# A change to a kernel

A Trainium2 kernel in raw Bass. Each change is traced through the code before it is run; then its result is given, and at the end why.

## The inputs

From the reference program:

~~~python
kernel_name = 'mk_seq_preln_d2_jaxref_r8_c1ba9e'
~~~

The reference program's inputs, by name, type and shape:

~~~text
L0_attn_x: float32 [4, 1024, 128]
L0_attn_W_in: float32 [128, 512]
L0_attn_conv_w: float32 [256, 1, 4]
L0_attn_conv_b: float32 [256]
L0_attn_W_x: float32 [256, 96]
L0_attn_W_dt: float32 [64, 256]
L0_attn_b_dt: float32 [256]
L0_attn_A_log: float32 [256, 16]
L0_attn_D: float32 [256]
L0_attn_W_out: float32 [256, 128]
L0_ffn_ln_g: float32 [128]
L0_ffn_ln_b: float32 [128]
L0_ffn_router_w: float32 [128, 8]
L0_ffn_eg: float32 [8, 128]
L0_ffn_eb: float32 [8, 128]
L0_ffn_W1: float32 [8, 128, 512]
L0_ffn_b1: float32 [8, 512]
L0_ffn_W2: float32 [8, 128, 512]
L0_ffn_b2: float32 [8, 512]
L0_ffn_Wo: float32 [8, 512, 128]
L0_ffn_bo: float32 [8, 128]
L1_attn_Wq: float32 [128, 128]
L1_attn_bq: float32 [128]
L1_attn_Wk: float32 [128, 128]
L1_attn_bk: float32 [128]
L1_attn_Wv: float32 [128, 128]
L1_attn_bv: float32 [128]
L1_attn_Wo: float32 [128, 128]
L1_attn_bo: float32 [128]
L1_attn_dist_emb: float32 [73, 8]
L1_ffn_shared_gate: float32 [128, 352]
L1_ffn_shared_up: float32 [128, 352]
L1_ffn_shared_down: float32 [352, 128]
L1_ffn_routed_gate: float32 [7, 128, 352]
L1_ffn_routed_up: float32 [7, 128, 352]
L1_ffn_routed_down: float32 [7, 352, 128]
L1_ffn_Wr: float32 [128, 7]
L1_ffn_routing_bias: float32 [7]
~~~

## The kernel

This version passes the check below. Parts that the changes do not touch are left out, as marked.

~~~python
from contextlib import ExitStack
import concourse.bass as bass
from concourse import mybir
P = 128
F32 = mybir.dt.float32
BF16 = mybir.dt.bfloat16
U32 = mybir.dt.uint32
I32 = mybir.dt.int32
ALU = mybir.AluOpType
ACT = mybir.ActivationFunctionType
AX = mybir.AxisListType.X
ds = bass.ds
# ... lines 13 to 114 left out
                        variance(c - 1)
                    if c >= 2:
                        finish(c - 2)
                variance(NC - 1)
                finish(NC - 2)
                finish(NC - 1)
                dve.wait_ge(s["normed"], NC)
                if after is not None:
                    after.fold(dve)
            @block.gpsimd
            def _(pool):
                if update is not None:
                    update.gather(pool)
                    return
                if after is not None:
                    after.scatter(pool, s["normed"], CT)
                    return
                for c in range(NC):
                    pool.wait_ge(s["averaged"], c + 1)
                    pool.tensor_tensor(out[:, tiles(c), :], src[:, tiles(c), :], wide(mean, c),
                                       ALU.subtract).then_inc(s["centred"], 1)
            @block.scalar
            def _(act):
                def root(c):
                    act.wait_ge(s["spread"], c + 1)
                    if c == 0:
                        act.wait_ge(s["epsed"], 1)
                    nc.scalar.activation(rstd[:, tiles(c)], var[:, tiles(c)], ACT.Sqrt, scale=var_scale / D,
                                         bias=eps[:, 0:1]).then_inc(s["rooted"], 1)
                for c in range(NC):
                    act.wait_ge(s["centred"], c + 1)
                    nc.scalar.activation(sq[:, c % 2, :, :], out[:, tiles(c), :], ACT.Square).then_inc(s["squared"], 1)
                    if c >= 1:
                        root(c - 1)
                root(NC - 1)
                if outT is not None:
                    for g in range(T // 4):
                        act.wait_ge(s["turned"], g + 1)
                        nc.scalar.activation(outT[:, 4 * P * g:4 * P * (g + 1)], tp[:, g % 4, :, :],
                                             ACT.Copy).then_inc(s["copied"], 1)
            if after is not None:
                @block.tensor
                def _(pe):
                    after.spread_bias(pe)
            if outT is not None:
                @block.tensor
                def _(pe):
                    for g in range(T // 4):
                        if g % (CT // 4) == 0:
                            pe.wait_ge(s["normed"], g // (CT // 4) + 1)
                        if g >= 4:
                            pe.wait_ge(s["copied"], g - 3)
                        for j in range(4):
                            last = pe.transpose(tp[:, g % 4, j, :], out[:, 4 * g + j, :], ident[:, :])
                        last.then_inc(s["turned"], 1)
                        if router is not None and g:
                            pe.wait_ge(s["copied"], g)
                            router.multiply(pe, outT, range(4 * g - 4, 4 * g))
                    if router is not None:
                        pe.wait_ge(s["copied"], T // 4)
                        router.multiply(pe, outT, range(T - 4, T))
class MambaWeights:
    def __init__(self, room, W_in, conv_w, W_x, W_dt, A_log, W_out):
        (DM, DI2), (R, DI), self.loads = W_in.shape, W_dt.shape, 9
        self.bdt_row = room.sb("bdt_row", [1, DI])
        C = DI // P
        self.win, self.wx = room.sb("win", [P, DI2]), room.sb("wx", [P, C, W_x.shape[1]])
        self.wdt, self.wout = room.sb("wdt", [R, DI]), room.sb("wout", [P, C, DM])
        self.cw, self.cb = room.sb("cw", [P, C, conv_w.shape[2]]), room.sb("cb", [P, C])
        self.A, self.D = room.sb("A", [P, C, A_log.shape[1]]), room.sb("D", [P, C])
        self.loaded = room.sem("weights_in")
    def load(self, nc, queue, W_in, conv_w, conv_b, W_x, W_dt, b_dt, A_log, D, W_out):
        for dst, src in ((self.win[:, :], W_in), (self.wx[:, :, :], W_x.rearrange("(c p) m -> p c m", p=P)),
                         (self.wdt[:, :], W_dt), (self.wout[:, :, :], W_out.rearrange("(c p) m -> p c m", p=P)),
                         (self.cw[:, :, :], conv_w.rearrange("(c p) o k -> p c (o k)", p=P)),
                         (self.cb[:, :], conv_b.rearrange("(c p) -> p c", p=P)),
                         (self.bdt_row[:, :], b_dt.rearrange("(o c) -> o c", o=1)),
                         (self.A[:, :, :], A_log.rearrange("(c p) n -> p c n", p=P)),
                         (self.D[:, :], D.rearrange("(c p) -> p c", p=P))):
            with nc.allow_non_contiguous_dma(reason="a few small vectors"):
# ... lines 195 to 203 stand in the diff
        self.units, self.span = units, range(-self.NS, self.NS * (units + 1) + 2)
        self.total = self.NS * units
        self.by_pool = [t % self.NS in by_pool for t in range(self.total)]
        self.pool_place, self.own_place = {}, {}
        for t in range(self.total):
            place = self.pool_place if self.by_pool[t] else self.own_place
            place[t] = len(place)
        self.pool_strides, self.own_strides = list(self.pool_place), list(self.own_place)
        self.use, self.emptied, self.by = {}, {}, []
        counts = {"act": 0, "dve": 0}
        for t in self.span:
            for kind, at, engine, _ in self.USES:
                unit = self.unit(kind, t - at)
                if unit is not None:
                    counts[engine] += 1
                    self.use[kind, unit], self.emptied[kind, unit] = len(self.use), (engine, counts[engine])
                    self.by.append((engine, counts[engine]))
    def unit(self, kind, t):
        unit = t // self.NS + (-1 if kind in self.FINISH else 1)
        return unit if t % self.NS == 0 and 0 <= unit < self.units else None
    def filled_at(self, t):
        return [(k, self.unit(k, t - at)) for k, at, _, _ in self.USES if self.unit(k, t - at) is not None]
    def emptied_at(self, t, engine):
        return [(k, self.unit(k, t - at)) for k, _, e, at in self.USES
                if e == engine and self.unit(k, t - at) is not None]
def mamba(nc, X, XN, XT, ident, weights):
    win, wx, wdt, wout, cw, cb = weights.win, weights.wx, weights.wdt, weights.wout, weights.cw, weights.cb
    Aneg, Dv = weights.A, weights.D
    NS, R, TAPS, DM = Aneg.shape[2], wdt.shape[0], cw.shape[2], wout.shape[2]
    DI = wdt.shape[1]
    C, W, TILES = DI // P, 512, 4
    HALVES = 2
    plan = Strides(XT.shape[1] // W, (1, 4, 7, 10, 13))
    total, NC, NB, NH, NK, NU = plan.total, 6, 2, 4, 4, 3
    hc = XN[:, :, :].rearrange("p (r c a) d -> p r c (a d)", r=NK, c=C)
    rows_dram = nc.dram_tensor("mamba_bc", (2, 2 * NS, W), F32, kind="Internal").ap()
    with Room(nc, "mb") as room:
        sb = room.sb
        ones, diag, wconv = sb("ones", [P, P]), sb("diag", [P, C, TAPS, P]), sb("wconv", [P, TAPS, DI])
        Ddiag = sb("Ddiag", [P, C, P])
        pre, act_in = sb("pre", [P, 4, W]), sb("act_in", [P, 2, 4, W])
        rows, BT = sb("rows", [R + 2 * NS, 2, W]), sb("BT", [P, 2, TILES, NS])
        delta, u, uT = sb("delta", [P, 2, C, W]), sb("u", [P, 2, C, W]), sb("uT", [P, 2, TILES, DI])
        ub, decay, pdrive = sb("ub", [P, NU, TILES, DI]), sb("decay", [P, NU, C, W]), sb("pdrive", [P, NB, C, W])
        h, carry, one = sb("h", [P, NH, C, W]), sb("carry", [P, NS, C]), sb("one", [1, W])
        Crep, Brep = sb("Crep", [P, NC, W]), sb("Brep", [P, NB, W])
        soft = pre[:, 0:C, :]
        yg, ygT = sb("yg", [P, TILES, DI]), sb("ygT", [P, C, W])
        Y, SL, G = room.ps("Y", [P, TILES, DI]), room.ps("SL", [P, 4, W]), room.ps("G", [P, 2, W])
        names = ("consts", "setup", "r_ok", "wide", "wconv_ok", "g_ok", "act_free", "dve_free", "silu_ok", "abs_ok", "soft_exp", "soft_ok",
                 "u_ok", "ub_ok", "drive_ok", "decay_ok", "pdrive_ok", "scan_ok", "carry_ok",
                 "hc_ok", "sum_ok", "gate_ok", "rows_out")
        s = {n: room.sem(n) for n in names}
        c_in, b_in = [room.sem(f"c_in{k}") for k in range(NC)], [room.sem(f"b_in{k}") for k in range(NB)]
        def xc(v, c):
            return act_in[:, v % 2, c, :]
        def sz(v):
            return act_in[:, v % 2, C:, :].rearrange("p a (b d) -> p (a b) d", d=DI)
        def token(v):
            return v * W
        def slot(t, c):
            return SL[:, (2 * t + c) % 4, :]
        def bank(kind, v):
            return G[:, plan.use[kind, v] % 2, :]
        freed = {"act": s["act_free"], "dve": s["dve_free"]}
        def emptied(kind, v):
            engine, count = plan.emptied[kind, v]
            return freed[engine], count
        with nc.Block() as block:
            @block.gpsimd
            def _(pool):
                pool.memset(ones[:, :], 1.0).then_inc(s["consts"], 1)
                pool.memset(one[:, :], 1.0).then_inc(s["consts"], 1)
                pool.wait_ge(weights.loaded, 16 * weights.loads)
                for c in range(C):
                    for k in range(TAPS):
                        pool.tensor_scalar(diag[:, c, k, :], ident[:, :], cw[:, c, k:k + 1], None,
                                           ALU.mult).then_inc(s["consts"], 1)
                def drive(t):
                    v, k = t // NS, plan.pool_place[t]
                    pool.wait_ge(s["u_ok"], v + 1)
                    pool.wait_ge(b_in[k % NB], 16 * (k // NB + 1))
                    if k >= NB:
                        pool.wait_ge(s["scan_ok"], 2 * plan.pool_strides[k - NB] + 2)
                    pool.tensor_tensor(pdrive[:, k % NB, :, :], u[:, v % 2, :, :],
                                       Brep[:, k % NB:k % NB + 1, :].broadcast_to([P, C, W]),
                                       ALU.mult).then_inc(s["pdrive_ok"], 1)
                def read_out(t):
                    pool.wait_ge(s["scan_ok"], 2 * t + 2)
                    pool.wait_ge(c_in[t % NC], 16 * (t // NC + 1))
                    if t >= NK:
                        pool.wait_ge(s["sum_ok"], t - NK + 1)
                    pool.tensor_tensor(hc[:, t % NK, :, :], h[:, t % NH, :, :],
                                       Crep[:, t % NC:t % NC + 1, :].broadcast_to([P, C, W]),
                                       ALU.mult).then_inc(s["hc_ok"], 1)
                for t in range(-2, total):
                    if t + 2 < total and plan.by_pool[t + 2]:
                        drive(t + 2)
                    if t >= 0:
                        read_out(t)
            @block.sync
            def _(sp):
                for t in range(total):
                    v = t // NS
                    if t % NS == 0:
                        sp.wait_ge(*emptied("dbl", v))
                        if v >= 2:
                            sp.wait_ge(s["hc_ok"], (v - 1) * NS)
                            sp.wait_ge(s["pdrive_ok"], (v - 1) * (len(plan.pool_place) // plan.units))
                        sp.dma_start(rows_dram[v % 2], rows[R:, v % 2, :]).then_inc(s["rows_out"], 16)
                        sp.wait_ge(s["rows_out"], 16 * (v + 1))
                    if plan.by_pool[t]:
                        k = plan.pool_place[t]
                        if k >= NB:
                            sp.wait_ge(s["pdrive_ok"], k - NB + 1)
                        sp.dma_start(Brep[:, k % NB, :], rows_dram[v % 2, t % NS:t % NS + 1, :].broadcast_to([P, W])
                                     ).then_inc(b_in[k % NB], 16)
                    if t >= NC:
                        sp.wait_ge(s["hc_ok"], t - NC + 1)
                    sp.dma_start(Crep[:, t % NC, :], rows_dram[v % 2, NS + t % NS:NS + t % NS + 1, :].broadcast_to([P, W])
                                 ).then_inc(c_in[t % NC], 16)
                for k in range(NC):
                    sp.wait_ge(c_in[k], 16 * len(range(k, total, NC)))
            @block.scalar
            def _(act):
                act.wait_ge(weights.loaded, 16 * weights.loads)
                nc.scalar.activation(Aneg[:, :, :], Aneg[:, :, :], ACT.Exp).then_inc(s["r_ok"], 1)
                def take(kind, v):
                    act.wait_ge(s["g_ok"], plan.use[kind, v] + 1)
                    if kind in ("conv0", "conv1"):
                        c = int(kind[-1])
                        if v:
                            act.wait_ge(*emptied("dt1", v - 1))
# ... lines 337 to 359 stand in the diff
                        act.wait_ge(s["gate_ok"], v - 1)
                        act.wait_ge(s["u_ok"], v - 1)
                    nc.scalar.activation(act_in[:, v % 2, :, :], pre[:, :, :], ACT.Silu).then_inc(s["silu_ok"], 1)
                def softplus(v):
                    act.wait_ge(s["g_ok"], plan.use["dt1", v] + 1)
                    act.wait_ge(s["silu_ok"], v + 1)
                    for c in range(C):
                        nc.scalar.activation(soft[:, c, :], bank(f"dt{c}", v), ACT.Abs).then_inc(s["abs_ok"], 1)
                    act.wait_ge(s["abs_ok"], (v + 1) * C)
                    nc.scalar.activation(soft, soft, ACT.Exp, scale=-1.0).then_inc(s["soft_exp"], 1)
                    act.wait_ge(s["soft_exp"], v + 1)
                    nc.scalar.activation(soft, soft, ACT.Ln, bias=1.0).then_inc(s["soft_ok"], 1)
                def weigh_u(t):
                    v, k = t // NS, plan.own_place[t]
                    act.wait_ge(*emptied("ut1", v))
                    act.wait_ge(*emptied("bt", v))
                    if k >= NU:
                        act.wait_ge(s["drive_ok"], (k - NU + 1) * C)
                    for a in range(TILES):
                        last = nc.scalar.activation(ub[:, k % NU, a, :], uT[:, v % 2, a, :], ACT.Identity,
                                                    scale=BT[:, v % 2, a, t % NS:t % NS + 1])
                    last.then_inc(s["ub_ok"], 1)
                def decays(t):
                    v, n = t // NS, t % NS
                    act.wait_ge(*emptied("dt1", v))
                    for c in range(C):
                        if plan.by_pool[t]:
                            if 2 * t + c >= 4:
                                act.wait_ge(s["scan_ok"], 2 * t + c - 3)
                            out = slot(t, c)
                        else:
                            k = plan.own_place[t]
                            if k >= NU:
                                act.wait_ge(s["scan_ok"], 2 * plan.own_strides[k - NU] + c + 1)
                            out = decay[:, k % NU, c, :]
                        nc.scalar.activation(out, delta[:, v % 2, c, :], ACT.Exp, scale=Aneg[:, c, n:n + 1]
                                             ).then_inc(s["decay_ok"], 1)
                act.wait_ge(s["setup"], 1)
                for t in plan.span:
                    if 0 <= t + 1 < total and not plan.by_pool[t + 1]:
                        weigh_u(t + 1)
                    if 0 <= t < total:
                        decays(t)
                    for kind, v in plan.emptied_at(t, "act"):
                        take(kind, v)
                    v = plan.unit("silu", t - 5)
                    if v is not None:
                        silu(v)
                    v = plan.unit("softplus", t - 9)
                    if v is not None:
                        softplus(v)
            @block.vector
            def _(dve):
                step = Steps(dve, s["setup"])
                dve.wait_ge(s["r_ok"], 1)
                step(dve.tensor_scalar(Aneg[:, :, :], Aneg[:, :, :], -1.0, None, ALU.mult))
                for c in range(C):
                    step(dve.tensor_scalar(Ddiag[:, c, :], ident[:, :], Dv[:, c:c + 1], None, ALU.mult))
                dve.wait_ge(s["wide"], 1)
                for k in range(0, TAPS, 2):
                    dve.tensor_tensor(wconv[:, k:k + 2, :], Y[:, k:k + 2, :],
                                      win[:, 0:DI].rearrange("p (o d) -> p o d", o=1).broadcast_to([P, 2, DI]),
                                      ALU.mult).then_inc(s["wconv_ok"], 1)
                def inputs(v):
                    if v >= 2:
                        dve.wait_ge(s["decay_ok"], 2 * NS * (v - 1))
                    dve.wait_ge(s["soft_ok"], v + 1)
                    for c in range(C):
                        dve.scalar_tensor_tensor(out=delta[:, v % 2, c, :], in0=bank(f"dt{c}", v), scalar=0.0,
                                                 in1=soft[:, c, :], op0=ALU.max, op1=ALU.add).then_inc(s["dve_free"], 1)
                    dve.wait_ge(*emptied("dt1", v))
                    dve.wait_ge(s["silu_ok"], v + 1)
                    if v >= 2:
                        dve.wait_ge(s["g_ok"], plan.use["ut1", v - 2] + 1)
                        dve.wait_ge(s["pdrive_ok"], (v - 1) * (len(plan.pool_place) // plan.units))
                    dve.tensor_tensor(u[:, v % 2, :, :], delta[:, v % 2, :, :], act_in[:, v % 2, 0:C, :],
                                      ALU.mult).then_inc(s["u_ok"], 1)
                def turned_inputs(v):
                    if v >= 2:
                        dve.wait_ge(s["ub_ok"], (v - 1) * (len(plan.own_place) // plan.units))
                    for k in range(2):
                        dve.wait_ge(s["g_ok"], plan.use[f"ut{k}", v] + 1)
                        dve.tensor_copy(uT[:, v % 2, 2 * k:2 * k + 2, :], bank(f"ut{k}", v).rearrange(
                            "p (a d) -> p a d", d=DI)).then_inc(s["dve_free"], 1)
                def gate(v):
                    dve.wait_ge(s["sum_ok"], (v + 1) * NS)
                    if v:
                        dve.wait_ge(s["g_ok"], plan.use["y1", v - 1] + 1)
                    dve.tensor_tensor(yg[:, :, :], Y[:, :, :], sz(v), ALU.mult).then_inc(s["gate_ok"], 1)
                def add_to_stream(v):
                    dve.wait_ge(s["g_ok"], plan.use["out", v] + 1)
# ... lines 451 to 456 stand in the diff
                        dve.wait_ge(s["hc_ok"], t - NH + 1)
                        done = (t - NH) // (2 * NS) * NS + min((t - NH) % (2 * NS) + 1, NS)
                        dve.wait_ge(s["carry_ok"], done)
                    for c in range(C):
                        dve.wait_ge(s["decay_ok"], 2 * t + c + 1)
                        if plan.by_pool[t]:
                            k = plan.pool_place[t]
                            dve.wait_ge(s["pdrive_ok"], k + 1)
                            a, b = slot(t, c), pdrive[:, k % NB, c, :]
                        else:
                            k = plan.own_place[t]
                            dve.wait_ge(s["drive_ok"], C * k + c + 1)
                            a, b = decay[:, k % NU, c, :], slot(t, c)
                        if v % HALVES:
                            dve.wait_ge(s["carry_ok"], v // 2 * NS + n + 1)
                            first = carry[:, n, c:c + 1]
                        else:
                            first = 0.0
                        dve.tensor_tensor_scan(h[:, t % NH, c, :], a, b, first, ALU.mult, ALU.add
                                               ).then_inc(s["scan_ok"], 1)
                def keep_state(t):
                    n = t % NS
                    dve.wait_ge(s["scan_ok"], 2 * t + 2)
                    if t >= 2 * NS:
                        dve.wait_ge(s["scan_ok"], 2 * (t - NS) + 2)
                    dve.tensor_reduce(carry[:, n, :], h[:, t % NH, :, W - 1:W], AX, ALU.max).then_inc(s["carry_ok"], 1)
                for t in plan.span:
                    if 0 <= t < total:
                        scan(t)
                    if 1 <= t <= total and (t - 1) // NS % HALVES == 0:
                        keep_state(t - 1)
                    v = plan.unit("gate", t - 2)
                    if v is not None:
                        gate(v)
                    v = plan.unit("inputs", t - 10)
                    if v is not None:
                        inputs(v)
# ... lines 494 to 499 stand in the diff
                dve.wait_ge(s["dve_free"], sum(engine == "dve" for engine, _ in plan.by))
            @block.tensor
            def _(pe):
                pe.wait_ge(s["consts"], 2 + C * TAPS)
                for k in range(TAPS):
                    for c in range(C):
                        last = pe.matmul(Y[:, k, c * P:(c + 1) * P], ones[:, :], diag[:, c, k, :], start=True,
                                         stop=True, skip_group_check=True)
                last.then_inc(s["wide"], 1)
                pe.wait_ge(s["wconv_ok"], TAPS // 2)
                pe.wait_ge(s["setup"], 1 + C)
                def convolve(v, c, taps):
                    at, first = token(v), v % HALVES == 0
                    for k in taps:
                        back = TAPS - 1 - k
                        lo = back if first else 0
                        last = pe.matmul(bank(f"conv{c}", v)[:, lo:], wconv[:, k, c * P:(c + 1) * P], XT[:, at - back + lo:at - back + W],
                                         start=(back == 0), stop=(k == 0), skip_group_check=True)
                    return last
                def fill(kind, v):
                    n = plan.use[kind, v]
                    out = bank(kind, v)
                    if n >= 2:
                        engine, count = plan.by[n - 2]
                        pe.wait_ge(freed[engine], count)
                    if kind in ("conv0", "conv1"):
                        convolve(v, int(kind[-1]), (3, 2))
                        return
                    if kind in ("z0", "z1"):
                        for a in range(2):
                            at = token(v) + (2 * int(kind[-1]) + a) * P
                            last = pe.matmul(out[:, a * DI:(a + 1) * DI], XT[:, at:at + P], win[:, DI:], start=True,
                                             stop=True, skip_group_check=True)
                    elif kind == "dbl":
                        pe.wait_ge(s["silu_ok"], v + 1)
                        for c in range(C):
                            last = pe.matmul(out[0:R + 2 * NS, :], wx[:, c, :], xc(v, c), start=(c == 0), stop=(c == C - 1))
                    elif kind == "bt":
                        for a in range(TILES):
                            for c in range(C):
                                last = pe.matmul(out[:, a * NS:(a + 1) * NS], xc(v, c)[:, a * P:(a + 1) * P],
                                                 wx[:, c, R:R + NS], start=(c == 0), stop=(c == C - 1),
                                                 skip_group_check=True)
                    elif kind in ("dt0", "dt1"):
                        c = int(kind[-1])
                        pe.wait_ge(*emptied("dbl", v))
                        pe.matmul(out, wdt[:, c * P:(c + 1) * P], rows[0:R, v % 2, :], start=True, stop=False)
                        last = pe.matmul(out, weights.bdt_row[:, c * P:(c + 1) * P], one[:, :], start=False, stop=True)
                    elif kind in ("ut0", "ut1"):
                        pe.wait_ge(s["u_ok"], v + 1)
                        for a in range(2):
                            tile = 2 * int(kind[-1]) + a
                            for c in range(C):
                                last = pe.transpose(out[:, a * DI + c * P:a * DI + (c + 1) * P],
                                                    u[:, v % 2, c, tile * P:(tile + 1) * P], ident[:, :])
                    elif kind in ("y0", "y1"):
                        c = int(kind[-1])
                        pe.wait_ge(s["gate_ok"], v + 1)
                        for a in range(TILES):
                            last = pe.transpose(out[:, a * P:(a + 1) * P], yg[:, a, c * P:(c + 1) * P], ident[:, :])
                    else:
                        pe.wait_ge(*emptied("y1", v))
                        for a in range(TILES):
                            for c in range(C):
                                last = pe.matmul(out[:, a * DM:(a + 1) * DM], ygT[:, c, a * P:(a + 1) * P], wout[:, c, :],
                                                 start=(c == 0), stop=(c == C - 1), skip_group_check=True)
                    last.then_inc(s["g_ok"], 1)
                def start_sums(v):
                    pe.wait_ge(s["silu_ok"], v + 1)
                    if v:
                        pe.wait_ge(s["gate_ok"], v)
                    for a in range(TILES):
                        for c in range(C):
                            pe.matmul(Y[:, a, c * P:(c + 1) * P], xc(v, c)[:, a * P:(a + 1) * P], Ddiag[:, c, :],
                                      start=(a % 2 == 0 and c == 0), stop=False, skip_group_check=True)
                def drives(t):
                    k = plan.own_place[t]
                    pe.wait_ge(s["ub_ok"], k + 1)
                    for c in range(C):
                        if 2 * t + c >= 4:
# ... lines 580 to 592 left out
                for t in plan.span:
                    if 0 <= t < total and not plan.by_pool[t]:
                        drives(t)
                    for c in range(C):
                        v = plan.unit("prepare", t - 3 * c - 1)
                        if v is not None:
                            convolve(v, c, (1, 0)).then_inc(s["g_ok"], 1)
                    for kind, v in plan.filled_at(t):
                        fill(kind, v)
                    unit, n = t // NS, t % NS
                    if n == 3 and 0 <= unit < plan.units:
                        start_sums(unit)
# ... lines 605 to 629 left out
        before, ones = sb("before", [P, P]), sb("ones", [P, P])
# ... lines 631 to 871 left out
def experts_ln(nc, Zs, Os, tile_expert, ident, experts):
# ... lines 873 to 877 left out
    with Room(nc, "e0") as room:
# ... lines 879 to 885 left out
        names = ("x_in0", "x_in1", "x_turned", "xT_ok", "A_ok", "B_ok",
                 "t2_ok", "clip_ok", "silu_ok", "t1_ok", "h_ok", "h_turned", "hT_ok", "O_ok", "o_add", "o_ok",
# ... lines 888 to 891 left out
        with nc.Block() as block:
# ... lines 893 to 953 left out
            def _(act):
# ... lines 955 to 961 left out
                def silu(T, q):
                    act.wait_ge(s["clip_ok"], T + 1)
                    nc.scalar.activation(sl[:, q, :], t2[:, q, :], ACT.Silu).then_inc(s["silu_ok"], 1)
# ... lines 965 to 981 left out
            def _(pool):
                with pool.Fori(0, NT // 2) as j:
                    for q in range(2):
                        T = j * 2 + q
                        pool.wait_ge(s["silu_ok"], T + 1)
# ... lines 987 to 1070 left out
def experts_swiglu(nc, buffer, Os, tile_expert, ident, experts, rows, slot, lead_copied):
# ... lines 1072 to 1075 left out
    with Room(nc, "e1") as room:
# ... lines 1077 to 1082 left out
        names = ("sent", "x_in0", "x_in1", "x_turned", "xT_ok", "A_ok", "B_ok", "silu_ok", "h_ok", "h_turned",
# ... lines 1084 to 1086 left out
        with nc.Block() as block:
# ... lines 1088 to 1155 left out
            def _(act):
# ... lines 1157 to 1163 left out
                def silu(T, q):
                    act.wait_ge(s["A_ok"], T + 1)
                    nc.scalar.activation(sl[:, q, :], A[:, q, 0:H], ACT.Silu).then_inc(s["silu_ok"], 1)
# ... lines 1167 to 1196 left out
            def _(dve):
                def gate_up(T, q):
                    dve.wait_ge(s["silu_ok"], T + 1)
# ... lines 1200 to 1427 left out
        S, T, AC = room.ps("S", [P, 2, 2, 512]), room.ps("T", [P, 3, 512]), room.ps("AC", [P, 512])
# ... lines 1429 to 1777 left out
~~~

## The check

Each version is built for the chip and then run in the instruction-level simulator with its race detector on. The run must end, and the outputs must be finite and agree with the reference within bounds. A version can fail by a data race, a semaphore race, a deadlock, NaN or inf, wrong values, a read of memory that it has not written, or a refusal by the build. The simulator fills memory that was never written with NaN and refuses most reads of bytes that still belong to an earlier tile.

## Change 1, to the kernel above

~~~diff
--- before.py
+++ after.py
@@ -195,9 +195,9 @@
                 queue.dma_start(dst, src).then_inc(self.loaded, 16)
 class Strides:
     NS, TOKENS = 16, 512
-    USES = (("conv0", 0, "act", 2), ("z0", 1, "act", 2), ("conv1", 3, "act", 5), ("z1", 4, "act", 5),
+    USES = (("conv0", 0, "act", 2), ("z0", 1, "dve", 2), ("conv1", 3, "act", 5), ("z1", 4, "dve", 5),
             ("dbl", 6, "act", 7), ("bt", 6, "act", 7), ("dt0", 8, "dve", 10), ("dt1", 8, "dve", 10),
-            ("ut0", 11, "dve", 12), ("ut1", 11, "dve", 12), ("y0", 13, "act", 14), ("y1", 13, "act", 14),
+            ("ut0", 11, "dve", 12), ("ut1", 11, "dve", 12), ("y0", 13, "dve", 14), ("y1", 13, "dve", 14),
             ("out", 15, "dve", 16))
     FINISH = ("y0", "y1", "out", "gate")
     def __init__(self, units, by_pool):
@@ -337,23 +337,14 @@
                             act.wait_ge(s["silu_ok"], v)
                         nc.scalar.activation(pre[:, c, :], bank(kind, v), ACT.Identity, bias=cb[:, c:c + 1]
                                              ).then_inc(s["act_free"], 1)
-                    elif kind in ("z0", "z1"):
-                        if v:
-                            act.wait_ge(s["silu_ok"], v)
-                        nc.scalar.copy(pre[:, C + int(kind[-1]), :], bank(kind, v)).then_inc(s["act_free"], 1)
                     elif kind == "dbl":
                         if v >= 2:
                             act.wait_ge(s["rows_out"], 16 * (v - 1))
                             act.wait_ge(s["g_ok"], plan.use["dt1", v - 2] + 1)
                         nc.scalar.copy(rows[:, v % 2, :], bank(kind, v)[0:R + 2 * NS, :]).then_inc(s["act_free"], 1)
-                    elif kind == "bt":
+                    else:
                         nc.scalar.copy(BT[:, v % 2, :, :], bank(kind, v)[:, 0:TILES * NS].rearrange(
                             "p (a n) -> p a n", n=NS)).then_inc(s["act_free"], 1)
-                    else:
-                        c = int(kind[-1])
-                        if v:
-                            act.wait_ge(s["g_ok"], plan.use["out", v - 1] + 1)
-                        nc.scalar.copy(ygT[:, c, :], bank(kind, v)).then_inc(s["act_free"], 1)
                 def silu(v):
                     act.wait_ge(*emptied("z1", v))
                     if v >= 2:
@@ -451,6 +442,18 @@
                     xs = X[:, TILES * v:TILES * (v + 1), :]
                     dve.tensor_tensor(xs, xs, bank("out", v).rearrange("p (a d) -> p a d", d=DM), ALU.add
                                       ).then_inc(s["dve_free"], 1)
+                def take(kind, v):
+                    c = int(kind[-1])
+                    dve.wait_ge(s["g_ok"], plan.use[kind, v] + 1)
+                    if kind in ("z0", "z1"):
+                        if v:
+                            dve.wait_ge(s["silu_ok"], v)
+                        out = pre[:, C + c, :]
+                    else:
+                        if v:
+                            dve.wait_ge(s["g_ok"], plan.use["out", v - 1] + 1)
+                        out = ygT[:, c, :]
+                    dve.tensor_copy(out, bank(kind, v)).then_inc(s["dve_free"], 1)
                 def scan(t):
                     v, n = t // NS, t % NS
                     if t >= NH:
@@ -494,6 +497,9 @@
                     v = plan.unit("turned_inputs", t - 12)
                     if v is not None:
                         turned_inputs(v)
+                    for kind, v in plan.emptied_at(t, "dve"):
+                        if kind in ("z0", "z1", "y0", "y1"):
+                            take(kind, v)
                     v = plan.unit("out", t - 16)
                     if v is not None:
                         add_to_stream(v)
~~~

### Trace

1. The hunks in order.
 - `USES`: z0, z1, y0, y1 change emptying engine from "act" to "dve". This moves `plan.emptied`, `plan.by` and all counts on `act_free` and `dve_free`.
 - ACT `take`: the z branch goes (write of `pre[:, C + c, :]`, wait `silu_ok >= v`), `bt` becomes the `else`, and the y branch goes (write of `ygT`, wait on `g_ok` of out v-1).
 - DVE `take`: new `tensor_copy` from G to `pre[:, 2:4, :]` or `ygT`, incrementing `dve_free`.
 - DVE loop: calls `take` after `turned_inputs` and before `add_to_stream`.

2. Counts. NS is 16. Prepare kinds of unit v are filled at t = 16(v-1)+at, and finish kinds at 16(v+1)+at. Unit 0 gives uses conv0=0, z0=1, conv1=2, z1=3, dbl=4, bt=5, dt0=6, dt1=7, ut0=8, ut1=9. ACT counts are conv0=1, conv1=2, dbl=3, bt=4. DVE counts are z0=1, z1=2, dt0=3, dt1=4, ut0=5, ut1=6. Issue order on DVE in a period is z0 at n=2, z1 at 5, `inputs` at 10, `turned_inputs` at 12, y at 14, and out at 16, which is n=0 of the next period, before z0 at 2. That is also fill order, so each threshold names the right increment. ACT empties at 2, 5, 7, 7 and agrees too. The final `dve_free` wait is computed from `plan.by` and follows the change.

3. Do the new operands suit the engine? `bank(kind, v)` is [P, 512] fp32 in PSUM and both destinations are [P, 512] fp32 in SBUF. VectorE may read PSUM and write SBUF. For z, `c` is 0 or 1, so `C + c` is 2 or 3 with C=2 (`xc` and `sz` use two halves of a four-row `act_in`). In bounds. `ACT.take` now sees only conv0, conv1, dbl and bt, so the bare `else` catches bt alone.

4. Could PE refill a bank that DVE is still reading? `fill` waits `freed[engine], count` from `plan.by[n - 2]`. z1 (n=3, bank 1) waits `dve_free >= 1`, the z0 copy. bt (n=5) waits `dve_free >= 2`. conv1 (n=2) waits `act_free >= 1`. Each bank is refilled only after its own emptier, and ACT and DVE read different banks at n=2. No collision in G.

5. WAR on `pre[:, 2:4]`: the previous silu reads it on ACT. The new code keeps `dve.wait_ge(s["silu_ok"], v)`. For v=1 it needs silu(0) complete. Closed. Softplus writes only `soft = pre[:, 0:C, :]`, disjoint from the z rows.

6. `ygT`: the readers are the out matmuls on PE. DVE waits for `g_ok` past out v-1 before rewriting, and that increment is on the last matmul, matmuls completing in program order. In the other direction `fill("out")` waits `emptied("y1", v)`, now a DVE count that follows y0's. Closed. `yg` is still protected by `gate`'s wait on `g_ok` of y1 v-1, which is not touched.

7. Deadlock? At start PE does conv0's first taps at t=-16 and finishes them at -15, then z0 at -15. DVE reaches z0 at t=-14 and waits `g_ok >= 2`, available. PE z1 at t=-12 waits the z0 copy. ACT silu(0) at -11 waits `dve_free >= 2`, and DVE issues that at its own t=-11.
 In steady state at n=5, DVE runs `scan(t)` first, which needs `decays(t)`. ACT issues `decays(t)` before `take` and `silu` in the same trip. At n=2 `gate` precedes the z0 copy and waits for `sum_ok`. The sum lines are left out, but `start_sums` at n=3 already waits for that gate, ahead of PE's z1 fill at n=4. At n=14 the y copies need only PE's n=13 fill, and out at n=15 needs those copies. No cycle appears in the printed lines.

8. The waits that went with the removed ACT branches. `silu(v)` begins with `act.wait_ge(*emptied("z1", v))` and reads the whole of `pre[:, :, :]`. Before the change this was `act_free >= 4` for v=0, counting conv0, z0, conv1 and z1, so it also waited for both ACT writes of `pre[:, 0:2]`. Now it is `dve_free >= 2`. Who orders conv0 and conv1, still written by ACT, before silu's read?

9. conv0: the z1 copy on DVE waits `g_ok >= 4`. PE reached z1 only after its conv1 fill, which waits `act_free >= 1`, conv0's increment. conv0 is therefore covered transitively.

10. conv1: its ACT write waits `g_ok >= 3` and increments `act_free` to 2. z1's fill waits `plan.by[1]`, which is ("dve", 1), the z0 copy. Nothing on PE before z1's `g_ok` waits `act_free >= 2`; the first that does is dbl (n=4 waits by[2]), and dbl itself waits `silu_ok >= v + 1`. So `dve_free >= 2` says nothing about conv1's activation.
 On ACT at t=-11 the sequence is `take("conv1", 0)` writing `pre[:, 1, :]`, then `silu(0)` reading `pre[:, 0:4, :]`. `silu` has no other wait at v=0.

11. Does the ACT queue itself order it? ACT is strict FIFO in issue, but the Trainium skill's VectorE page warns that same-engine read-after-write is not made safe that way: it measured stale reads on DVE and for a ScalarE accumulator output used as the next op's scale, and says AWS's compiler treats such pairs as needing a semaphore. Its ScalarE page says back-to-back ACTIVATEs overlap by about 93 ns. The code around obeys this: `softplus` waits `abs_ok` and `soft_exp` between its own ACT steps. conv1 to silu is exactly such a pair, adjacent, with no completion wait.

12. Does a later unit escape? For v=1, z1's fill still waits z0's DVE count. For v=2 silu adds `gate_ok >= 1` and `u_ok >= 1`, both of unit 0. Neither covers conv1 of unit v. The gap is there in every unit.

13. Other users of the removed ordering: `weigh_u` waits `emptied("bt", v)`, still an ACT count after BT's copy; `dt0` waits `emptied("dbl", v)`, also ACT; SP does likewise. The conv takes for v≥1 wait `silu_ok >= v` and `emptied("dt1", v - 1)`, so their WAR remains closed. These hold.

14. Weighing: banks, counts, `ygT` and progress all hold. One fault remains, certain on every schedule since no chain of semaphores joins the two: ACT's write of `pre[:, 1, :]` by conv1 and ACT's silu read of it. The forecast is that the race detector reports it at `silu(0)`. The simulated values could be right, so a data race is the expected first failure; the chance left for a pass is that the detector treats ACT program order as enough.

Verdict before the run: it fails with a data race (chance of passing: 6 in 100).

### Result

The version failed with a data race.

~~~text
RaceCondition: Single-core race (core 0)
READ(mb_pre) without proper synchronization with prior op WRITE(mb_pre) which is Activation instruction #19, but this READ is only synchronized with Activation instructions through #18.
Prior Instruction I-1337 : ACT Activation wait:S[mb_g_ok]>=3 out=[dt.float32@mb_pre_set+512:[[2048, 128], [1, 512]]] in=[dt.float32@mb_G_set:[[1024, 128], [1, 512]], dt.float32@mw_cb_set+1:[[2, 128], [1, 1]], 1, 0] func=ActivationFunctionType.Identity  update:S[mb_act_free]++1
Current Instruction I-1339 : ACT Activation wait:S[mb_dve_free]>=2 out=[dt.float32@mb_act_in_set:[[4096, 128], [1, 2048]]] in=[dt.float32@mb_pre_set:[[2048, 128], [1, 2048]], 0, 1, 0] func=ActivationFunctionType.Silu  update:S[mb_silu_ok]++1
~~~

## Trying a fix

Step 10 found it: I-1337, Activation instruction #19, is conv1's write of `mb_pre` at +512; I-1339 is `silu(0)`, whose `mb_dve_free` >= 2 counts only DVE copies and orders ACT through #18. The repair tried here supplies conv1's own `act_free` count.

~~~diff
--- before.py
+++ after.py
@@ -347,4 +347,5 @@
                             "p (a n) -> p a n", n=NS)).then_inc(s["act_free"], 1)
                 def silu(v):
+                    act.wait_ge(*emptied("conv1", v))
                     act.wait_ge(*emptied("z1", v))
                     if v >= 2:
~~~

The added wait is `act_free >= 4 * v + 2`, which covers both conv writes of unit v; the kept `dve_free` wait covers both z copies. ACT issues conv1 before `silu` in the same trip, so the wait cannot block itself. `ygT`, the z rows and the G banks keep explicit waits. The remaining risk is a second fault hidden behind the first, perhaps a wait cycle through left-out PE sum lines; it looks small. Chance of passing: 92 in 100.

The patched version passed the check.

In the simulator the run shows no second fault behind the race and no wait cycle through the left-out sum lines, the risk that the forecast left open; the patched version was not run on a chip. The patch cures the fault: `silu` now waits for conv1's completion. All of the change stays, and only the possible overlap of conv1's activation with `silu` is given up.

## Why change 1 failed

The rule is that issue order on ACT does not order a read after a write, as the check's message shows; the Trainium skill's VectorE page supports it with stale reads measured for other pairs. Before the change z1's count was `act_free >= 4` for unit 0, which took in conv1. Harm on a chip is not settled: row 1 is read only after row 0's 512 elements, while the ScalarE page gives an overlap of about 93 ns.

The trace in hindsight. Step 10 decided it, and step 9's transitive cover of conv0 agrees with the message. Step 7 rests partly on left-out sum lines; the first run stopped at the race, and the patched version's run to the end bears out its finding of no deadlock. Step 12's claim about later units follows from the printed code, but part of `drives`, whose results `scan` waits for, is left out, and no run reached a later unit with the fault in place. The first result settles step 14's doubt: the detector does not accept ACT program order.

To carry over. When one producer of a buffer moves to another engine, recheck each wait on its counter: the old count may also have covered earlier writes by the engine that stays, including a same-engine write just before the read.
